# Setup work rescheduled: FP8 weight transpose and output-bias product moved in PSUM and in time, third statistics group split, mask wait delayed

A Trainium2 kernel in raw Bass, reviewed for correctness before it was run.

## The reference

~~~python
import numpy as np
import jax
import jax.numpy as jnp
def _softmax(x, axis=-1):
    return jax.nn.softmax(x, axis=axis)
def _gelu(x):
    return jax.nn.gelu(x, approximate=True)
def _silu(x):
    return jax.nn.silu(x)
def _sigmoid(x):
    return jax.nn.sigmoid(x)
def _layernorm(x, axis=-1, eps=1e-05):
    m = jnp.mean(x, axis=axis, keepdims=True)
    v = jnp.var(x, axis=axis, keepdims=True)
    return (x - m) / jnp.sqrt(v + eps)
def _scatter_add(tgt, idx, src, axis=0):
    return tgt.at[idx].add(src)
def _segment_sum(src, seg, n):
    return jax.ops.segment_sum(src, seg, n)
kernel_name = 'mk_prb_d1_jaxref_r8_5bf8eb'
def setup_inputs(seed: int=0):
    np.random.seed(seed)
    _w = jnp.asarray
    def _L0_attn_setup():
        import jax, jax.numpy as jnp
        import numpy as np
        import math
        HIDDEN = 256
        NUM_HEADS = 16
        HEAD_SIZE = HIDDEN // NUM_HEADS
        BATCH = 2
        SEQ = 256
        key = jax.random.key(seed)
        k_x, k_wq, k_bq, k_wo, k_bo = jax.random.split(key, 5)
        scale_in = 1.0 / math.sqrt(HIDDEN)
        return {'x': jax.random.normal(k_x, (BATCH, SEQ, HIDDEN), dtype=jnp.float32), 'Wqkv': jax.random.normal(k_wq, (HIDDEN, 3 * HIDDEN), dtype=jnp.float32) * scale_in, 'bqkv': jax.random.normal(k_bq, (3 * HIDDEN,), dtype=jnp.float32) * 0.01, 'Wo': jax.random.normal(k_wo, (HIDDEN, HIDDEN), dtype=jnp.float32) * scale_in, 'bo': jax.random.normal(k_bo, (HIDDEN,), dtype=jnp.float32) * 0.01}
    _L0_attn_in = _L0_attn_setup()
    def _L0_ffn_setup():
        import jax, jax.numpy as jnp
        import numpy as np
        _FP8_DTYPE = jnp.float8_e4m3fn
        _FP8_MAX = 448.0
        key = jax.random.key(seed)
        k_x, k_w = jax.random.split(key)
        B, S, IN, OUT = (2, 1024, 256, 256)
        x = jax.random.normal(k_x, (B, S, IN), dtype=jnp.float32)
        w_f32 = jax.random.normal(k_w, (OUT, IN), dtype=jnp.float32) * 0.02
        weight = w_f32.astype(_FP8_DTYPE)
        weight_scale = jnp.asarray(1.5, dtype=jnp.float32)
        input_scale = jnp.asarray(0.75, dtype=jnp.bfloat16)
        return {'x': x, 'weight': weight, 'weight_scale': weight_scale, 'input_scale': input_scale}
    _L0_ffn_in = _L0_ffn_setup()
    _d = {'L0_attn_x': _L0_attn_in['x'], 'L0_attn_Wqkv': _L0_attn_in['Wqkv'], 'L0_attn_bqkv': _L0_attn_in['bqkv'], 'L0_attn_Wo': _L0_attn_in['Wo'], 'L0_attn_bo': _L0_attn_in['bo'], 'L0_ffn_weight': _L0_ffn_in['weight'], 'L0_ffn_weight_scale': _L0_ffn_in['weight_scale'], 'L0_ffn_input_scale': _L0_ffn_in['input_scale']}
    _x0 = _d['L0_attn_x']
    _d['L0_attn_x'] = jax.random.normal(jax.random.fold_in(jax.random.key(seed), 1), (8, 256, 256), dtype=_x0.dtype)
    del _x0
    return _d
def reference(L0_attn_x, L0_attn_Wqkv, L0_attn_bqkv, L0_attn_Wo, L0_attn_bo, L0_ffn_weight, L0_ffn_weight_scale, L0_ffn_input_scale):
    def _L0_attn_ref(x, Wqkv, bqkv, Wo, bo):
        import jax, jax.numpy as jnp
        import numpy as np
        import math
        HIDDEN = 256
        NUM_HEADS = 16
        HEAD_SIZE = HIDDEN // NUM_HEADS
        BATCH = 2
        SEQ = 256
        b, s, _ = x.shape
        kqv = x @ Wqkv + bqkv
        kqv = kqv.reshape(b, s, 3, NUM_HEADS, HEAD_SIZE)
        q = kqv[:, :, 0]
        k = kqv[:, :, 1]
        v = kqv[:, :, 2]
        scores = jnp.einsum('bsnh,btnh->bnst', k, q) / math.sqrt(HEAD_SIZE)
        ones = jnp.ones_like(scores)
        scores = jnp.triu(scores) + -10000.0 * jnp.tril(ones, k=-1)
        attn = jax.nn.softmax(scores, axis=2)
        out = jnp.einsum('bnkq,bknh->bqnh', attn, v)
        out = out.reshape(b, s, NUM_HEADS * HEAD_SIZE)
        return out @ Wo + bo
    def _L0_ffn_ref(x, weight, weight_scale, input_scale):
        import jax, jax.numpy as jnp
        import numpy as np
        _FP8_DTYPE = jnp.float8_e4m3fn
        _FP8_MAX = 448.0
        orig_dtype = x.dtype
        w = weight.astype(orig_dtype) * weight_scale.astype(orig_dtype)
        s_f32 = input_scale.astype(jnp.float32)
        x_scaled = x.astype(jnp.float32) / s_f32
        x_fp8 = jnp.clip(x_scaled, -_FP8_MAX, _FP8_MAX).astype(_FP8_DTYPE)
        x_qdq = x_fp8.astype(orig_dtype) * s_f32.astype(orig_dtype)
        return jnp.einsum('bsi,oi->bso', x_qdq, w)
    x = L0_attn_x
    xn = _layernorm(x, axis=-1)
    x = x + _L0_attn_ref(xn, L0_attn_Wqkv, L0_attn_bqkv, L0_attn_Wo, L0_attn_bo) + _L0_ffn_ref(xn, L0_ffn_weight, L0_ffn_weight_scale, L0_ffn_input_scale)
    return x
_drawn_inputs = setup_inputs
def setup_inputs(seed=0):
    import zlib
    import numpy as np
    out = dict(_drawn_inputs(seed))
    spreads = {}
    factors = {'L0_attn_bqkv': 5.51, 'L0_attn_bo': 6.672}
    for name, (base, spread) in spreads.items():
        noise = np.random.default_rng([zlib.crc32(name.encode()), seed]).standard_normal(out[name].shape)
        drawn = base * np.exp(spread * noise) if base else spread * noise
        out[name] = jnp.asarray(drawn.astype(out[name].dtype))
    for name, factor in factors.items():
        out[name] = (out[name] * factor).astype(out[name].dtype)
    return out
~~~

## The kernel before

This version passed the check below.

Parts that the change does not touch are left out, as marked.

~~~python
from contextlib import ExitStack
import concourse.bass as bass
from concourse import mybir
ALU = mybir.AluOpType
ACT = mybir.ActivationFunctionType
AX_X = mybir.AxisListType.X
BF16 = mybir.dt.bfloat16
FP16 = mybir.dt.float16
F32 = mybir.dt.float32
I32 = mybir.dt.int32
U8 = mybir.dt.uint8
U16 = mybir.dt.uint16
P = 128
B = 8
S = 256
D = 256
H = 16
HD = D // H
TB = S // P
KT = D // P
HALF = H // 2
SLOTS = 6
EPS = 1e-5
SCALE = HD ** -0.5
MASKED = -10000.0 / SCALE
FP8_MAX = 448.0
PARTS = 3
Q_BLOCKS = (0, 0, 1, 2)
K_BLOCKS = (2, 1, 0, 0)
RUN = 3 * HD
PROD = 2 * RUN
Q_READ = 112
ROW_MAX = PROD
ROW_MASK = PROD + PARTS
MB = 5
MASK_ROWS = -(-P // MB)
K_SOFT = PROD + PARTS
K_MAX = ROW_MASK + MASK_ROWS
G = 2.0 ** 24
MASK_C = 16.0
NVC = HD + 1
USES = {
# ... lines 43 to 45 left out
EARLY = B - 2
USES_BEFORE = {"A": [("k", 0), ("k", 1)], "B": [("xT", 0), ("q", 0), ("xT", 1), ("q", 1), ("v", 0)]}
FIRST, LAST = -1, B + 1
LOOP = range(2, 6)
# ... lines 50 to 86 left out
def build(nc, x, wqkv, bqkv, wo, bo, w8, w8_scale, in_scale, out):
    ctx = ExitStack()
    with ctx:
        def sb(name, shape, dt=F32):
            return ctx.enter_context(nc.sbuf_tensor(name, shape, dt))
        def psum(name, shape, dt=F32):
            return ctx.enter_context(nc.psum_tensor(name, shape, dt))
        def sem(name):
            return ctx.enter_context(nc.semaphore(name))
# ... lines 96 to 103 left out
        wqk_sb = sb("wqk_sb", [P, KT, 2 * D])
        wo_sb = sb("wo_sb", [P, KT, D])
        bqk_row = sb("bqk_row", [2 * KT, P])
        bqk_ordered = sb("bqk_ordered", [2 * KT, P])
        bqk_col = sb("bqk_col", [P, 2 * KT])
        bv_all = sb("bv_all", [P, D])
        bo_all = sb("bo_all", [P, D])
        bv_T = sb("bv_T", [P, KT, P])
        out_bias = sb("out_bias", [P, D])
        w8_raw = sb("w8_raw", [P, KT, D], U8)
        w8_wide = sb("w8_wide", [P, KT, D], U16)
        w8_mag = sb("w8_mag", [P, KT, D], U16)
        w8_sign = sb("w8_sign", [P, KT, D], U16)
        w8_bits = sb("w8_bits", [P, KT, D], U16)
        w8_bf = sb("w8_bf", [P, KT, D], BF16)
        w8T = sb("w8T", [P, KT, D], BF16)
        in_scale_bf = sb("in_scale_bf", [P, 1], BF16)
        in_scale_f = sb("in_scale_f", [P, 1])
# ... lines 122 to 124 left out
        NT = B * TB
# ... lines 126 to 166 left out
        scratch = {qk: nc.dram_tensor(f"{qk}_scratch", (2, 2, rows, HALF, S), BF16, kind="Internal").ap()
                   for qk, rows in (("q", q_rows), ("k", HD * len(K_BLOCKS)))}
        ps1 = psum("ps1", [P, 1024])
        ps2 = psum("ps2", [P, 1024])
        pso = psum("pso", [P, 2, 2, S])
        bank = {"A": psum("bankA", [P, 512]), "B": psum("bankB", [P, 512])}
        AT = {"q": (0, 1, 2), "k": (2, 1, 0)}
        x_landed = [sem(f"x{g}_landed") for g in range(3)]
        w_landed, bqk_landed, ffn_landed = sem("w_landed"), sem("bqk_landed"), sem("ffn_landed")
        wv_landed, proj_landed = sem("wv_landed"), sem("proj_landed")
        passed = sem("passed")
        floor_ready = sem("floor_ready")
        const_ready, pool_chain = sem("const_ready"), sem("pool_chain")
        w_ordered = sem("w_ordered")
        mask_landed = sem("mask_landed")
        init_dve = sem("init_dve")
        bqk_ready, bqk_mm, bqk_col_ready = sem("bqk_ready"), sem("bqk_mm"), sem("bqk_col_ready")
        v_ones_ready = sem("v_ones_ready")
        bias_mm, bv_T_ready, out_bias_ready = sem("bias_mm"), sem("bv_T_ready"), sem("out_bias_ready")
        std_ready = sem("std_ready")
        dve_chain, w8_mm, w8T_ready = sem("dve_chain"), sem("w8_mm"), sem("w8T_ready")
        w8_ready = sem("w8_ready")
        xn_ready, xT_mm, xT_ready = sem("xn_ready"), sem("xT_mm"), sem("xT_ready")
# ... lines 190 to 213 left out
        STACK_DMAS = 4
        SPILL_DMAS = 4
        WARM_UP = 18
        MASK_DMAS = 8
        CONSTS = 3
        X_GROUPS = ((0, TB), (TB, 2 * TB), (2 * TB, B * TB))
# ... lines 220 to 229 left out
        def _(sp):
            for par in range(2):
                sp.sem_inc(out_landed[par], 16)
            def load_x(g):
                lo, hi = X_GROUPS[g]
                sp.dma_start(x_all[:, lo:hi, :], x_tok[:, lo:hi, :]).then_inc(x_landed[g], 16)
            w_in = wqkv.rearrange("(k p) n -> p k n", p=P)
            load_x(0)
            sp.dma_start(wqkv_sb[:, :, 0:2 * D], w_in[:, :, 0:2 * D]).then_inc(w_landed, 16)
            sp.dma_start(bqk_row[:], bqkv[0:2 * D].rearrange("(m p) -> m p", p=P)).then_inc(bqk_landed, 16)
            load_x(1)
            for t, src in ((in_scale_bf[:], in_scale.partition_broadcast(P)),
                           (w8_scale_f[:], w8_scale.partition_broadcast(P)),
                           (w8_raw[:], w8.bitcast(U8).rearrange("(k p) n -> p k n", p=P))):
                sp.dma_start(t, src).then_inc(ffn_landed, 16)
            sp.dma_start(wqkv_sb[:, :, 2 * D:], w_in[:, :, 2 * D:]).then_inc(wv_landed, 16)
            sp.dma_start(bv_all[:], bqkv[2 * D:3 * D].partition_broadcast(P)).then_inc(wv_landed, 16)
            load_x(2)
            sp.dma_start(bo_all[:], bo.partition_broadcast(P)).then_inc(proj_landed, 16)
            sp.dma_start(wo_sb[:], wo.rearrange("(k p) n -> p k n", p=P)).then_inc(proj_landed, 16)
            again = Q_READ - ROW_MAX
            sp.wait_ge(const_ready, CONSTS)
            for par in range(2):
                fixed = [(scratch["q"][par, half, HD * len(Q_BLOCKS):], fixed_q[0:again]) for half in range(2)]
                fixed += [(k_stack[ROW_MAX:K_MAX, par], fixed_k[:]), (q_stack[Q_READ:K_MAX, par], fixed_q[again:])]
                for dst, rows in fixed:
                    r, heads = rows.shape[0], dst.shape[1]
                    sp.dma_start(dst, rows.rearrange("r t p -> r (t p)").unsqueeze(1).to_broadcast([r, heads, S])).then_inc(mask_landed, 16)
            sp.wait_ge(mask_landed, MASK_DMAS * 16)
            def spill(b, par, qk, first):
                j = "qk".index(qk)
                if first:
                    wait(sp, part1_ready, 2 * b + j + 1, passed)
                    for half in range(2):
                        wait(sp, stack_landed[half], 16 * STACK_DMAS * (b - 1), passed)
                else:
                    wait(sp, split_ready, 2 * b + j + 1, passed)
                blocks = (Q_BLOCKS, K_BLOCKS)[j]
                at = [i for i, part in enumerate(blocks) if (part == 0) == first]
                src = parts[qk][:, par, AT[qk][0]] if first else parts[qk][:, par, 1:3] if qk == "q" else parts[qk][:, par, 0:2]
                for half in range(2):
                    rows = scratch[qk][par, half, HD * at[0]:HD * at[-1] + HD]
                    s = src[:, half].unsqueeze(1).to_broadcast([P, 2, S]) if first else src[:, :, half]
                    sp.dma_start(rows.rearrange("(i d) h t -> (d h) i t", i=2), s).then_inc(spilled[j], 16)
            def stack(b, par, half):
                wait(sp, ph2_mm, SLOTS * (b - 2) + 3 * half + 3, passed)
                heads = slice(HALF * half, HALF * half + HALF)
                for j, (stack_sb, qk, runs) in enumerate(((q_stack, "q", ((0, 0, RUN), (RUN, HD, Q_READ - RUN))),
                                                          (k_stack, "k", ((0, HD, RUN), (RUN, 0, RUN))))):
                    wait(sp, spilled[j], 16 * SPILL_DMAS * (b + 1), passed)
                    for to, at, rows in runs:
                        sp.dma_start(stack_sb[to:to + rows, par, heads, :],
                                     scratch[qk][par, half, at:at + rows]).then_inc(stack_landed[half], 16)
            def max_to_stack(b, par, half):
                wait(sp, max_rows_ready, 2 * b + half + 1, passed)
                sp.dma_start(q_stack[ROW_MAX:ROW_MASK, par, HALF * half:HALF * half + HALF, :],
                             max_rows[:, half, :]).then_inc(max_landed[half], 16)
            def run(st):
# ... lines 288 to 290 left out
                if st.has(-2):
                    wait(sp, y_ready, n - 1, passed)
                    sp.dma_start(out[bass.ds(n - 2, 1)].rearrange("b (t p) d -> p (b t) d", p=P),
                                 y[:, p]).then_inc(out_landed[p], 16)
                if st.does("max_h1"):
                    max_to_stack(n, p, 1)
                if st.does("xT"):
                    for first in (True, False):
                        spill(n + 2, p, "q", first)
                        spill(n + 2, p, "k", first)
                    stack(n + 2, p, 0)
                if st.has(1):
                    max_to_stack(n + 1, 1 - p, 0)
                if st.does("xT"):
                    stack(n + 2, p, 1)
            for b in range(2):
                for first in (True, False):
                    spill(b, b, "q", first)
                    spill(b, b, "k", first)
                stack(b, b, 0)
                stack(b, b, 1)
            all_steps(sp, run)
            for par in range(2):
                sp.wait_ge(out_landed[par], 16 + 16 * B // 2)
        @block.gpsimd
        def _(pool):
            steps = [0]
            def link(ins):
                steps[0] += 1
                ins.then_inc(pool_chain, 1)
                pool.wait_ge(pool_chain, steps[0])
            pool.memset(ident[:], 0.0)
            pool.memset(later[:], 1.0)
            pool.memset(ones[:], 1.0)
            pool.memset(fixed_q[:], 0.0)
            link(pool.memset(fixed_k[:], 0.0))
            link(pool.affine_select(out=ident[:], in_=ident[:], compare_op=ALU.not_equal, fill=1.0,
                                    base=0, pattern=[[-1, P]], channel_multiplier=1))
            pool.tensor_copy(ident_bf[:], ident[:]).then_inc(const_ready, 1)
            link(pool.memset(fixed_k[0:PARTS], 1.0))
            link(pool.affine_select(out=fixed_q[:], in_=fixed_q[:], compare_op=ALU.is_ge, fill=G,
                                    base=MB * PARTS, pattern=[[0, TB], [1, P]], channel_multiplier=-MB))
            for j in range(MB):
                link(pool.affine_select(out=fixed_q[:], in_=fixed_q[:], compare_op=ALU.not_equal, fill=G ** -j,
                                        base=MB * PARTS - j, pattern=[[0, TB], [1, P]], channel_multiplier=-MB))
                ins = pool.affine_select(out=fixed_k[:], in_=fixed_k[:], compare_op=ALU.not_equal,
                                         fill=-MASK_C * G ** j,
                                         base=MB * PARTS - j, pattern=[[0, TB], [1, P]], channel_multiplier=-MB)
                if j < MB - 1:
                    link(ins)
            ins.then_inc(const_ready, 1)
            pool.affine_select(out=later[:], in_=later[:], compare_op=ALU.is_gt, fill=0.0,
                               base=0, pattern=[[-1, P]], channel_multiplier=1).then_inc(const_ready, 1)
            link(pool.memset(neg_floor[:], -MASKED))
            pool.affine_select(out=neg_floor[:, TB - 1], in_=neg_floor[:, TB - 1], compare_op=ALU.not_equal,
                               fill=3.0e38, base=-(P - 1), pattern=[[0, HALF]],
# ... lines 347 to 360 left out
            def round_x(b, par):
                wait(pool, quant_dve, 4 * b + 4, passed)
                pool.tensor_tensor(x_sum[:], x_clip[:, par], x_big[:, par], ALU.add).then_inc(quant_pool, 1)
                wait(pool, quant_pool, 2 * b + 1, passed)
                wait(pool, ffn_mm, b - 1, passed)
                pool.tensor_tensor(xq[:, par], x_sum[:], x_big[:, par], ALU.subtract).then_inc(quant_pool, 1)
            def residual(b):
                wait(pool, y1_ready, b, passed)
                pool.tensor_tensor(xb[:], x_all[:, bass.ds(TB * b, TB), :],
                                   out_bias[:].unsqueeze(1).to_broadcast([P, TB, D]),
                                   ALU.add).then_inc(xb_ready, 1)
            def run(st):
                n, p = st.n, st.par
# ... lines 374 to 383 left out
                if st.has(0):
                    causal(n, 3)
                if st.has(1) and st.like > FIRST:
                    round_x(n + 1, 1 - p)
                if st.has(0):
                    causal(n, 4)
                if st.has(1) and st.like > FIRST:
                    residual(n + 1)
                if st.has(0):
                    causal(n, 5)
            pool.wait_ge(split_ready, 2)
            for qk in "qk":
                split(pool, 1, 1, qk)
            pool.wait_ge(out_bias_ready, 1)
            for g in range(3):
                pool.wait_ge(x_landed[g], 16)
# ... lines 400 to 402 left out
        def _(act):
            def square_roots(g):
                lo, hi = X_GROUPS[g]
                act.wait_ge(init_dve, 2 * g + 1)
                act.activation(std[:, lo:hi], var_eps[:, lo:hi], ACT.Sqrt).then_inc(std_ready, 1)
            def exponentials(st, b, i):
                c = SLOTS * b + i
                act.wait_ge(ph2_mm, c + 1)
                wait(act, pv_mm, c - 1)
                ps = ps1 if st.like == B - 1 and i % 2 else ps2
                act.activation(probs[:, i % 2, :], ps[:], ACT.Exp, scale=SCALE).then_inc(exp_done, 1)
            def part1(b, par, qk, bk):
# ... lines 415 to 427 left out
            def o_out(b, half):
                c = 2 * b + half
                act.wait_ge(pv_mm, SLOTS * b + 3 * half + 3)
                wait(act, o_mm, c - 1)
                act.activation(o_raw[:, half], pso[:, half], ACT.Copy).then_inc(o_raw_ready, 1)
            def oT_out(b, half, bk):
                c = 2 * b + half
# ... lines 435 to 500 left out
            act.wait_ge(v_ones_ready, 1)
            values_out(0, 0)
            square_roots(2)
            all_steps(act, run)
        @block.vector
        def _(dve):
            steps = [0]
            def link(ins, s=dve_chain):
                steps[0] += 1
                ins.then_inc(s, 1)
                dve.wait_ge(s, steps[0])
            def moments(lo, hi):
                for t in range(lo, hi):
                    ins = dve.bn_stats(stats[:, t, :], x_all[:, t, :])
                return ins
            def statistics(g):
                lo, hi = X_GROUPS[g]
                for t in range(lo, hi):
                    ins = dve.bn_aggr(mean_var[:, t, :], stats[:, t, :])
                link(ins)
                dve.tensor_scalar(var_eps[:, lo:hi], mean_var[:, lo:hi, 1], EPS, None, ALU.add).then_inc(init_dve, 1)
                dve.wait_ge(std_ready, g + 1)
                link(dve.reciprocal(rstd0[:, lo:hi], std[:, lo:hi]))
                link(dve.tensor_tensor(rstd_sq[:, lo:hi], rstd0[:, lo:hi], rstd0[:, lo:hi], ALU.mult))
                link(dve.tensor_tensor(rstd_e[:, lo:hi], rstd_sq[:, lo:hi], var_eps[:, lo:hi], ALU.mult))
                link(dve.tensor_scalar(rstd_f[:, lo:hi], rstd_e[:, lo:hi], -0.5, 1.5, ALU.mult, ALU.add))
                dve.tensor_tensor(rstd[:, lo:hi], rstd0[:, lo:hi], rstd_f[:, lo:hi], ALU.mult).then_inc(init_dve, 1)
                dve.wait_ge(init_dve, 2 * g + 2)
            def normalise(b, par):
                wait(dve, xT_mm, b - 1)
                for t in range(TB):
                    i = TB * b + t
                    ins = dve.tensor_scalar(xn[:, par, t, :], x_all[:, bass.ds(i, 1), :].rearrange("p t d -> p (t d)"),
                                            mean_var[:, bass.ds(i, 1), 0], rstd[:, bass.ds(i, 1)],
                                            ALU.subtract, ALU.mult)
                ins.then_inc(xn_ready, 1)
            def scales():
                dve.wait_ge(ffn_landed, 3 * 16)
                link(dve.tensor_copy(in_scale_f[:], in_scale_bf[:]))
                dve.tensor_tensor(ffn_scale[:], in_scale_f[:], w8_scale_f[:], ALU.mult)
                link(dve.reciprocal(inv_in_scale[:], in_scale_f[:]))
            def fp8_weight():
                link(dve.tensor_copy(w8_wide[:], w8_raw[:]))
                dve.tensor_scalar(w8_mag[:], w8_wide[:], 0x7F, 7, ALU.bitwise_and, ALU.logical_shift_left)
                link(dve.tensor_scalar(w8_sign[:], w8_wide[:], 0x80, 8, ALU.bitwise_and, ALU.logical_shift_left))
                link(dve.tensor_tensor(w8_bits[:], w8_mag[:], w8_sign[:], ALU.bitwise_or))
                dve.tensor_scalar(w8_bf[:], w8_bits[:].bitcast(FP16), 256.0, None, ALU.mult).then_inc(w8_ready, 1)
            def clip_x(b, par):
                dve.wait_ge(xT_ready, b + 1)
                dve.tensor_scalar(x_over[:], xT[:, par], inv_in_scale[:, 0:1], FP8_MAX,
                                  ALU.mult, ALU.min).then_inc(quant_dve, 1)
                dve.wait_ge(quant_dve, 4 * b + 1)
                wait(dve, quant_pool, 2 * (b - 1))
                dve.tensor_scalar(x_clip[:, par], x_over[:], -FP8_MAX, None, ALU.max).then_inc(quant_dve, 1)
                dve.wait_ge(quant_dve, 4 * b + 2)
                dve.tensor_scalar(x_exp[:].bitcast(I32), x_clip[:, par].bitcast(I32), 0x7F800000, None,
                                  ALU.bitwise_and).then_inc(quant_dve, 1)
                dve.wait_ge(quant_dve, 4 * b + 3)
                dve.tensor_scalar(x_big[:, par], x_exp[:], 2.0 ** -6, 1.5 * 2.0 ** 20, ALU.max, ALU.mult).then_inc(quant_dve, 1)
            def maxima(st, b, i):
                half, j = i // 3, i % 3
                dve.wait_ge(ph1_mm, SLOTS * b + i + 1)
                ps = ps2 if st.like == FIRST and i % 2 else ps1
                if j == 0:
                    src, dst = ps[:].rearrange("p (h s) -> p h s", h=HALF), row_max[:, half, 0, :]
# ... lines 566 to 568 left out
            def negate_and_split(b, half):
                c = 2 * b + half
                at = SLOTS * c
                dve.wait_ge(max_done, SLOTS * b + 3 * half + 3)
                wait(dve, e_ready, c - 1)
                dve.scalar_tensor_tensor(out=neg_max[:, half], in0=row_max[:, half], scalar=-1.0,
                                         in1=neg_floor[:], op0=ALU.mult, op1=ALU.min).then_inc(neg_step, 1)
                dve.wait_ge(neg_step, at + 1)
                wait(dve, max_mm, c - 1)
                dve.tensor_copy(neg_parts[:, half, :, 0, :], neg_max[:, half]).then_inc(neg_step, 1)
                dve.tensor_scalar(e_arg[:, half], neg_max[:, half], MASKED, 0.0, ALU.add, ALU.min).then_inc(neg_step, 1)
                dve.wait_ge(neg_step, at + 2)
                dve.tensor_tensor(neg_r1[:, half], neg_max[:, half], neg_parts[:, half, :, 0, :],
                                  ALU.subtract).then_inc(neg_step, 1)
                dve.wait_ge(neg_step, at + 4)
                dve.tensor_copy(neg_parts[:, half, :, 1, :], neg_r1[:, half]).then_inc(neg_step, 1)
                dve.wait_ge(neg_step, at + 5)
                dve.tensor_tensor(neg_parts[:, half, :, 2, :], neg_r1[:, half], neg_parts[:, half, :, 1, :],
                                  ALU.subtract).then_inc(neg_step, 1)
            def rest1(b, par, qk, bk):
# ... lines 589 to 591 left out
                for half in range(2):
                    ins = dve.scalar_tensor_tensor(out=rest[qk][:, half, :], in0=bank[bk][:, half * S:half * S + S],
                                                   scalar=bqk_col[:, KT * j + half:KT * j + half + 1],
                                                   in1=parts[qk][:, par, AT[qk][0], half, :], op0=ALU.add, op1=ALU.subtract)
                ins.then_inc(rest_ready, 1)
            def masked_part(b, par, half, bk):
# ... lines 598 to 604 left out
            def sum_o(b, half, bk):
# ... lines 606 to 608 left out
                dve.tensor_tensor(o_sum[:, half], bank[bk][:].rearrange("p (h d) -> p h d", h=H)[:, :, 0:NVC],
                                  o_masked[:, half], ALU.add).then_inc(norm_step, 1)
            def divide_o(b, half):
                c = 2 * b + half
# ... lines 613 to 619 left out
            def run(st):
                n, p = st.n, st.par
                if st.does("xT") and st.like > 0:
                    normalise(n + 2, p)
                if st.has(-2):
                    b = n - 2
                    dve.wait_ge(proj_mm, b + 1)
                    wait(dve, out_landed[p], 8 * (b - p) + 16)
                    src = pso[:, 0] if st.like == B + 1 else bank["A"][:].rearrange("p (t d) -> p t d", t=TB)
                    dve.tensor_tensor(y[:, p], src, y1[:, p],
                                      ALU.add).then_inc(y_ready, 1)
                if st.has(1):
                    maxima(st, n + 1, 0)
                if st.does("max_h1"):
                    negate_and_split(n, 1)
                if st.has(1):
                    maxima(st, n + 1, 1)
                if st.has(1) and st.like > FIRST:
                    clip_x(n + 1, 1 - p)
                if st.does("xT"):
                    rest1(n + 2, p, "q", "B")
                if st.has(1):
                    maxima(st, n + 1, 2)
                if st.does("xT"):
                    rest1(n + 2, p, "k", "A")
                if st.has(-1):
                    masked_part(n - 1, 1 - p, 1, "B")
                if st.has(1):
                    negate_and_split(n + 1, 0)
                if st.like == FIRST:
                    normalise(2, 0)
                if st.has(-1):
                    sum_o(n - 1, 1, "A")
                if st.has(1):
                    maxima(st, n + 1, 3)
                if st.has(-1):
                    divide_o(n - 1, 1)
                if st.has(0):
                    dve.wait_ge(ffn_mm, n + 1)
                    dve.wait_ge(xb_ready, n + 1)
                    dve.scalar_tensor_tensor(out=y1[:, p], in0=bank["A"][:].rearrange("p (t d) -> p t d", t=TB),
                                             scalar=ffn_scale[:, 0:1], in1=xb[:], op0=ALU.mult, op1=ALU.add).then_inc(y1_ready, 1)
                if st.has(1):
                    maxima(st, n + 1, 4)
                if st.has(0):
                    masked_part(n, p, 0, "B")
                if st.has(1):
                    maxima(st, n + 1, 5)
                if st.like == FIRST:
                    clip_x(0, 0)
                if st.like == EARLY:
                    negate_and_split(n + 1, 1)
                if st.has(0):
                    sum_o(n, 0, "B")
                    divide_o(n, 0)
            for g in range(2):
                dve.wait_ge(x_landed[g], 16)
                link(moments(*X_GROUPS[g]))
                statistics(g)
                normalise(g, g)
                if g == 0:
                    dve.wait_ge(bqk_landed, 16)
                    dve.tensor_copy(bqk_ordered[:].rearrange("m (d h) -> m d h", d=HD),
                                    bqk_row[:].rearrange("m (h d) -> m d h", d=HD)).then_inc(bqk_ready, 1)
            dve.wait_ge(bqk_mm, 1)
            dve.tensor_copy(bqk_col[:], ps1[:, 0:2 * KT]).then_inc(bqk_col_ready, 1)
            scales()
            dve.wait_ge(bqk_col_ready, 1)
            at, last = X_GROUPS[2]
            rest1(0, 0, "q", "B")
            split(dve, 0, 0, "q")
            dve.wait_ge(x_landed[2], 16)
            moments(at, at + 3)
            rest1(0, 0, "k", "A")
            split(dve, 0, 0, "k")
            moments(at + 3, at + 5)
            rest1(1, 1, "q", "B")
            moments(at + 5, at + 8)
            rest1(1, 1, "k", "A")
            link(moments(at + 8, last))
            fp8_weight()
            dve.wait_ge(bias_mm, 1)
            dve.tensor_copy(bv_T[:], pso[:, 0, 0].rearrange("p (k m) -> p k m", k=KT)).then_inc(bv_T_ready, 1)
            statistics(2)
            dve.wait_ge(w8_mm, 1)
            dve.tensor_copy(w8T[:], ps2[:].bitcast(BF16)[:, 0:KT * D].rearrange("p (k o) -> p k o", k=KT)).then_inc(w8T_ready, 1)
            dve.wait_ge(bias_mm, 2)
            dve.wait_ge(proj_landed, 2 * 16)
            dve.tensor_tensor(out_bias[:], pso[:, 1, 0], bo_all[:], ALU.add).then_inc(out_bias_ready, 1)
            dve.wait_ge(floor_ready, 1)
            all_steps(dve, run)
        @block.tensor
        def _(pe):
            def take(st, bk, name):
                if st is None:
                    before = taken[bk][-1] if taken[bk] else None
                    taken[bk].append((name, sum(who == name for who, _ in taken[bk])))
                else:
                    before = st.use_before(bk, name)
                if before:
                    who, b = before
                    s, per_batch, count = read[who]
                    pe.wait_ge(s, per_batch * b + count)
                return bank[bk]
            taken = {"A": [], "B": []}
            def phase1(st, b, par, i):
                half, j = i // 3, i % 3
                c = SLOTS * b + i
                if st.like == FIRST:
                    ps = (ps1, ps2)[i % 2]
                    wait(pe, max_done, c - 1)
                else:
# ... lines 732 to 747 left out
            def phase2(st, b, par, i):
                half, j = i // 3, i % 3
                if st.like == B - 1:
                    ps = (ps2, ps1)[i % 2]
                    pe.wait_ge(max_done, SLOTS * B)
                    if i == 1:
                        pe.wait_ge(max_rows_ready, 2 * B)
                    pe.wait_ge(exp_done, SLOTS * b + max(i - 1, 0))
                else:
                    ps = ps2
                    wait(pe, exp_done, SLOTS * b + i)
                if j == 0:
# ... lines 760 to 764 left out
                                       q_stack[0:K_SOFT, par, hh, :], start=True, stop=True)
                else:
                    for h in range(HALF):
                        hh = HALF * half + h
                        mm = pe.matmul(ps[:, h * P:h * P + P], k_stack[0:K_SOFT, par, hh, P:S],
                                       q_stack[0:K_SOFT, par, hh, P:S], start=True, stop=True)
                mm.then_inc(ph2_mm, 1)
            def values(st, b, par, i):
                half, j = i // 3, i % 3
                pe.wait_ge(causal_done, SLOTS * b + i + 1)
                if j == 0:
                    wait(pe, o_raw_ready, 2 * (b - 1) + half + 1)
                    if half == 0:
                        pe.wait_ge(v_ready, b + 1)
                    if st.like == 0:
                        pe.wait_ge(out_bias_ready, 1)
                pr = probs[:, i % 2, :]
                if j < 2:
                    for q in range(4):
                        mm = pe.matmul(pso[32 * q:32 * q + 32, half, j, :], v_sb[:, par, 0, HALF * half + 4 * j + q, :],
                                       pr[:, q * S:q * S + S], start=(j == 0), stop=False, skip_group_check=True)
                else:
                    for g in range(2):
                        for q in range(4):
                            h = 4 * g + q
                            mm = pe.matmul(pso[32 * q:32 * q + 32, half, g, P:S], v_sb[:, par, 1, HALF * half + h, :],
                                           pr[:, h * P:h * P + P], start=False, stop=True, skip_group_check=True)
                mm.then_inc(pv_mm, 1)
            def transpose_x(st, b, par):
                pe.wait_ge(xn_ready, b + 1)
                dst = take(st, "B", "xT")
# ... lines 796 to 818 left out
            def transpose_max(st, b, half, bk):
                pe.wait_ge(neg_step, 6 * (2 * b + half) + 6)
                dst = take(st, bk, f"max_h{half}").ap().bitcast(BF16)
                for t in range(TB):
                    mm = pe.transpose(dst[0:PARTS * HALF, t * P:t * P + P],
                                      neg_parts[:, half, t].rearrange("p r h -> p (r h)"), ident_bf[:])
                mm.then_inc(max_mm, 1)
            def suffix(st, b, par, half):
# ... lines 827 to 833 left out
            def transpose_o(st, b, half, bk):
                pe.wait_ge(o_raw_ready, 2 * b + half + 1)
                dst = take(st, bk, f"o{half}")
                for t in range(TB):
                    for g in range(2):
                        at = (2 * t + g) * P
                        mm = pe.transpose(dst[:, at:at + P], o_raw[:, half, g, t * P:t * P + P], ident[:])
                mm.then_inc(o_mm, 1)
            def transpose_norm_o(st, b, half):
# ... lines 843 to 861 left out
            def project_o(st, b, k):
                pe.wait_ge(oT_ready, 2 * b + k + 1)
                if st.like == B:
                    dst = pso[:, 0].rearrange("p g t -> p (g t)")
                elif k == 0:
                    dst = take(st, "A", "proj")
                else:
                    dst = bank["A"]
                for t in range(TB):
                    mm = pe.matmul(dst[:, t * D:t * D + D], oT[:, k, t * P:t * P + P], wo_sb[:, k],
                                   start=(k == 0 and t == 0), stop=(k == KT - 1), skip_group_check=True)
                if k == KT - 1:
                    mm.then_inc(proj_mm, 1)
            def transpose_max_early(b):
                pe.wait_ge(neg_step, 6 * (2 * b + 1) + 6)
                dst = ps1[:].bitcast(BF16)
                for t in range(TB):
                    mm = pe.transpose(dst[0:PARTS * HALF, t * P:t * P + P],
                                      neg_parts[:, 1, t].rearrange("p r h -> p (r h)"), ident_bf[:])
                mm.then_inc(max_mm, 1)
            for k in range(KT):
                mm = pe.transpose(pso[:, 0, 0, k * P:k * P + P], bv_all[:, k * P:k * P + P], ident[:])
            mm.then_inc(bias_mm, 1)
            pe.wait_ge(bv_T_ready, 1)
            pe.wait_ge(proj_landed, 2 * 16)
            for k in range(KT):
                mm = pe.matmul(pso[:, 1, 0], bv_T[:, k], wo_sb[:, k], start=(k == 0), stop=(k == KT - 1))
            mm.then_inc(bias_mm, 1)
            pe.wait_ge(w8_ready, 1)
            for k in range(KT):
                for o in range(KT):
                    mm = pe.transpose(ps2[:].bitcast(BF16)[:, k * D + o * P:k * D + o * P + P], w8_bf[:, o, k * P:k * P + P], ident_bf[:])
            mm.then_inc(w8_mm, 1)
            pe.wait_ge(mask_landed, MASK_DMAS * 16)
            pe.wait_ge(w8T_ready, 1)
            pe.wait_ge(const_ready, CONSTS)
            def run(st):
                n, p = st.n, st.par
                for i in range(SLOTS):
                    if st.has(1):
                        phase1(st, n + 1, 1 - p, i)
                        if i == (4 if st.like == FIRST else 5):
                            transpose_max(st, n + 1, 0, "B")
                    if st.has(0) and st.like < B - 1:
                        phase2(st, n, p, i)
                    elif st.has(0):
                        for j in ((0, 1) if i == 0 else (i + 1,) if i + 1 < SLOTS else ()):
                            phase2(st, n, p, j)
                    if i > 0 and st.has(0):
                        values(st, n, p, i - 1)
                    if st.like == B and i == 0:
                        suffix(st, n - 1, 1 - p, 1)
                    if i == 0 and st.has(-1):
                        values(st, n - 1, 1 - p, SLOTS - 1)
                    if i == 0:
                        if st.has(-1):
                            transpose_norm_o(st, n - 1, 0)
# ... lines 919 to 927 left out
                    elif i == 2:
                        if st.does("xT"):
                            project_qk(st, n + 2, p, "k", "A")
                        if st.has(-1) and st.like < B:
                            suffix(st, n - 1, 1 - p, 1)
                    elif i == 3:
# ... lines 934 to 937 left out
                        if st.has(0):
                            pe.wait_ge(quant_pool, 2 * n + 2)
                            tokens_by(take(st, "A", "ffn"), xq[:, p], w8T[:]).then_inc(ffn_mm, 1)
                    elif i == 4:
                        if st.has(0):
# ... lines 943 to 955 left out
_INS = ["L0_attn_x", "L0_attn_Wqkv", "L0_attn_bqkv", "L0_attn_Wo", "L0_attn_bo", "L0_ffn_weight",
        "L0_ffn_weight_scale", "L0_ffn_input_scale"]
def kernel(**inputs):
# ... lines 959 to 964 left out
    for name in _INS:
        a = _np.ascontiguousarray(inputs[name])
        arrays[f"in_{name}_dram"] = a
        args.append(nc.dram_tensor(f"in_{name}_dram", a.shape, _mybir.dt.from_np(a.dtype), kind="ExternalInput").ap())
    args.append(nc.dram_tensor("out_0_dram", (B, S, D), _mybir.dt.float32, kind="ExternalOutput").ap())
# ... lines 970 to 973 left out
~~~

## The change

The change shortens the stretch before the first attention scores. The mask wait on the SP queue moves behind batch 0's spills. The inverse standard deviation of group 2, the copy of the transposed FP8 weight and the output-bias product move into the first pipeline step. The weight transpose leaves `ps2` for the unused half of `pso[:, 0]`, so `phase1` can start in `ps2` without waiting for `w8T_ready`. The `w8T_ready` wait moves to the first `values` call, where it protects `pso`.

~~~diff
--- before.py
+++ after.py
@@ -254,9 +254,8 @@
                 fixed += [(k_stack[ROW_MAX:K_MAX, par], fixed_k[:]), (q_stack[Q_READ:K_MAX, par], fixed_q[again:])]
                 for dst, rows in fixed:
                     r, heads = rows.shape[0], dst.shape[1]
                     sp.dma_start(dst, rows.rearrange("r t p -> r (t p)").unsqueeze(1).to_broadcast([r, heads, S])).then_inc(mask_landed, 16)
-            sp.wait_ge(mask_landed, MASK_DMAS * 16)
             def spill(b, par, qk, first):
                 j = "qk".index(qk)
                 if first:
                     wait(sp, part1_ready, 2 * b + j + 1, passed)
@@ -306,8 +305,10 @@
             for b in range(2):
                 for first in (True, False):
                     spill(b, b, "q", first)
                     spill(b, b, "k", first)
+                if b == 0:
+                    sp.wait_ge(mask_landed, MASK_DMAS * 16)
                 stack(b, b, 0)
                 stack(b, b, 1)
             all_steps(sp, run)
             for par in range(2):
@@ -512,14 +513,16 @@
             def moments(lo, hi):
                 for t in range(lo, hi):
                     ins = dve.bn_stats(stats[:, t, :], x_all[:, t, :])
                 return ins
-            def statistics(g):
+            def variances(g):
                 lo, hi = X_GROUPS[g]
                 for t in range(lo, hi):
                     ins = dve.bn_aggr(mean_var[:, t, :], stats[:, t, :])
                 link(ins)
                 dve.tensor_scalar(var_eps[:, lo:hi], mean_var[:, lo:hi, 1], EPS, None, ALU.add).then_inc(init_dve, 1)
+            def inverse_std(g):
+                lo, hi = X_GROUPS[g]
                 dve.wait_ge(std_ready, g + 1)
                 link(dve.reciprocal(rstd0[:, lo:hi], std[:, lo:hi]))
                 link(dve.tensor_tensor(rstd_sq[:, lo:hi], rstd0[:, lo:hi], rstd0[:, lo:hi], ALU.mult))
                 link(dve.tensor_tensor(rstd_e[:, lo:hi], rstd_sq[:, lo:hi], var_eps[:, lo:hi], ALU.mult))
@@ -538,12 +541,13 @@
                 dve.wait_ge(ffn_landed, 3 * 16)
                 link(dve.tensor_copy(in_scale_f[:], in_scale_bf[:]))
                 dve.tensor_tensor(ffn_scale[:], in_scale_f[:], w8_scale_f[:], ALU.mult)
                 link(dve.reciprocal(inv_in_scale[:], in_scale_f[:]))
-            def fp8_weight():
+            def fp8_weight_fields():
                 link(dve.tensor_copy(w8_wide[:], w8_raw[:]))
                 dve.tensor_scalar(w8_mag[:], w8_wide[:], 0x7F, 7, ALU.bitwise_and, ALU.logical_shift_left)
                 link(dve.tensor_scalar(w8_sign[:], w8_wide[:], 0x80, 8, ALU.bitwise_and, ALU.logical_shift_left))
+            def fp8_weight():
                 link(dve.tensor_tensor(w8_bits[:], w8_mag[:], w8_sign[:], ALU.bitwise_or))
                 dve.tensor_scalar(w8_bf[:], w8_bits[:].bitcast(FP16), 256.0, None, ALU.mult).then_inc(w8_ready, 1)
             def clip_x(b, par):
                 dve.wait_ge(xT_ready, b + 1)
@@ -646,8 +650,9 @@
                     masked_part(n - 1, 1 - p, 1, "B")
                 if st.has(1):
                     negate_and_split(n + 1, 0)
                 if st.like == FIRST:
+                    inverse_std(2)
                     normalise(2, 0)
                 if st.has(-1):
                     sum_o(n - 1, 1, "A")
                 if st.has(1):
@@ -665,8 +670,13 @@
                     masked_part(n, p, 0, "B")
                 if st.has(1):
                     maxima(st, n + 1, 5)
                 if st.like == FIRST:
+                    dve.wait_ge(w8_mm, 1)
+                    dve.tensor_copy(w8T[:], pso[:, 0, 1].bitcast(BF16).rearrange("p (k o) -> p k o", k=KT)).then_inc(w8T_ready, 1)
+                    dve.wait_ge(bias_mm, 2)
+                    dve.wait_ge(proj_landed, 2 * 16)
+                    dve.tensor_tensor(out_bias[:], pso[:, 1, 0], bo_all[:], ALU.add).then_inc(out_bias_ready, 1)
                     clip_x(0, 0)
                 if st.like == EARLY:
                     negate_and_split(n + 1, 1)
                 if st.has(0):
@@ -674,17 +684,19 @@
                     divide_o(n, 0)
             for g in range(2):
                 dve.wait_ge(x_landed[g], 16)
                 link(moments(*X_GROUPS[g]))
-                statistics(g)
+                variances(g)
+                inverse_std(g)
                 normalise(g, g)
                 if g == 0:
                     dve.wait_ge(bqk_landed, 16)
                     dve.tensor_copy(bqk_ordered[:].rearrange("m (d h) -> m d h", d=HD),
                                     bqk_row[:].rearrange("m (h d) -> m d h", d=HD)).then_inc(bqk_ready, 1)
             dve.wait_ge(bqk_mm, 1)
             dve.tensor_copy(bqk_col[:], ps1[:, 0:2 * KT]).then_inc(bqk_col_ready, 1)
             scales()
+            fp8_weight_fields()
             dve.wait_ge(bqk_col_ready, 1)
             at, last = X_GROUPS[2]
             rest1(0, 0, "q", "B")
             split(dve, 0, 0, "q")
@@ -695,18 +707,13 @@
             moments(at + 3, at + 5)
             rest1(1, 1, "q", "B")
             moments(at + 5, at + 8)
             rest1(1, 1, "k", "A")
-            link(moments(at + 8, last))
             fp8_weight()
             dve.wait_ge(bias_mm, 1)
             dve.tensor_copy(bv_T[:], pso[:, 0, 0].rearrange("p (k m) -> p k m", k=KT)).then_inc(bv_T_ready, 1)
-            statistics(2)
-            dve.wait_ge(w8_mm, 1)
-            dve.tensor_copy(w8T[:], ps2[:].bitcast(BF16)[:, 0:KT * D].rearrange("p (k o) -> p k o", k=KT)).then_inc(w8T_ready, 1)
-            dve.wait_ge(bias_mm, 2)
-            dve.wait_ge(proj_landed, 2 * 16)
-            dve.tensor_tensor(out_bias[:], pso[:, 1, 0], bo_all[:], ALU.add).then_inc(out_bias_ready, 1)
+            link(moments(at + 8, last))
+            variances(2)
             dve.wait_ge(floor_ready, 1)
             all_steps(dve, run)
         @block.tensor
         def _(pe):
@@ -776,8 +783,9 @@
                     wait(pe, o_raw_ready, 2 * (b - 1) + half + 1)
                     if half == 0:
                         pe.wait_ge(v_ready, b + 1)
                     if st.like == 0:
+                        pe.wait_ge(w8T_ready, 1)
                         pe.wait_ge(out_bias_ready, 1)
                 pr = probs[:, i % 2, :]
                 if j < 2:
                     for q in range(4):
@@ -881,26 +889,28 @@
                 mm.then_inc(max_mm, 1)
             for k in range(KT):
                 mm = pe.transpose(pso[:, 0, 0, k * P:k * P + P], bv_all[:, k * P:k * P + P], ident[:])
             mm.then_inc(bias_mm, 1)
-            pe.wait_ge(bv_T_ready, 1)
-            pe.wait_ge(proj_landed, 2 * 16)
-            for k in range(KT):
-                mm = pe.matmul(pso[:, 1, 0], bv_T[:, k], wo_sb[:, k], start=(k == 0), stop=(k == KT - 1))
-            mm.then_inc(bias_mm, 1)
             pe.wait_ge(w8_ready, 1)
             for k in range(KT):
                 for o in range(KT):
-                    mm = pe.transpose(ps2[:].bitcast(BF16)[:, k * D + o * P:k * D + o * P + P], w8_bf[:, o, k * P:k * P + P], ident_bf[:])
+                    mm = pe.transpose(pso[:, 0, 1].bitcast(BF16)[:, k * D + o * P:k * D + o * P + P], w8_bf[:, o, k * P:k * P + P], ident_bf[:])
             mm.then_inc(w8_mm, 1)
             pe.wait_ge(mask_landed, MASK_DMAS * 16)
-            pe.wait_ge(w8T_ready, 1)
             pe.wait_ge(const_ready, CONSTS)
+            def bias_product():
+                pe.wait_ge(bv_T_ready, 1)
+                pe.wait_ge(proj_landed, 2 * 16)
+                for k in range(KT):
+                    mm = pe.matmul(pso[:, 1, 0], bv_T[:, k], wo_sb[:, k], start=(k == 0), stop=(k == KT - 1))
+                mm.then_inc(bias_mm, 1)
             def run(st):
                 n, p = st.n, st.par
                 for i in range(SLOTS):
                     if st.has(1):
                         phase1(st, n + 1, 1 - p, i)
+                        if st.like == FIRST and i == 1:
+                            bias_product()
                         if i == (4 if st.like == FIRST else 5):
                             transpose_max(st, n + 1, 0, "B")
                     if st.has(0) and st.like < B - 1:
                         phase2(st, n, p, i)
~~~

## The check

The check is the build for the chip, then a run in the instruction-level simulator with its race detector on. The run must end, and the outputs must be finite and agree with the reference within bounds. The ways it can end:

A. it passes
B. a data race: two accesses to the same memory (SBUF, PSUM or DRAM) that nothing orders, a PSUM bank conflict among them
C. a semaphore race: a wait that different increments can meet, or an increment or clear that is not ordered with a wait and can change what the wait sees
D. deadlock or hang: instructions wait on each other for ever, whether the build finds the cycle, the simulator stops, or the run times out
E. NaN or inf turns up in an output or on the way
F. wrong values: finite, but they differ from the reference by more than the check allows
G. a read of memory that was never written or still holds another tile's data, or an access out of bounds
H. the build refuses the kernel: no space, an operand or instruction that the hardware rules do not allow, or a check of the builder such as low-precision accumulation
I. the chip stops the program with an error

## The review, before the run

**PSUM, `pso`: least trusted.** `pso` is `[P, 2, 2, S]` fp32, so `pso[:, 0]` is 2 × 256 × 4 = 2048 bytes, exactly one bank, and `pso[:, 1]` is the next. `pso[:, 0, 0]` (bias transpose) and `pso[:, 0, 1]` (new home of the weight transpose) are the two halves of one bank, on all 128 partitions.

Tensor engine order is now: bias transposes into `pso[:, 0, 0]`, `bias_mm` = 1, `pe.wait_ge(w8_ready, 1)`, then four bf16 transposes into `pso[:, 0, 1]`.

Vector engine order is: `fp8_weight()`, whose last instruction raises `w8_ready`, then `dve.wait_ge(bias_mm, 1)`, then `dve.tensor_copy(bv_T[:], pso[:, 0, 0]...)`.

The increment that releases the transposes therefore comes before the read of `pso[:, 0, 0]`. Nothing between `w8_ready` and the transposes waits for `bv_T_ready`. That wait used to stand ahead of them and has moved into `bias_product()`, which runs in the first step after the transposes.

By the VectorE cycle table the copy lasts roughly (120 + 256)/0.96 ≈ 390 ns, and the transposes start in the same interval. If the tensor engine is the late one, `bias_mm` wakes the copy just as the tensor engine goes on to the weight transposes, and they still overlap.

The bytes are disjoint, but the Trainium skill's PSUM page says a TensorE write and a VectorE read of one bank and quadrant collide even at disjoint columns. The old code used `ps2` for the weight and waited for `bv_T_ready`, so it had neither problem. A `bv_T_ready` wait before the weight transposes would close this.

**Other PSUM use, safe.**
- `bias_product` accumulates in `pso[:, 1, 0]`, the other bank, with `start` at k = 0. The `out_bias` read waits for `bias_mm` 2.
- `values` at step 0 waits for `w8T_ready` and `out_bias_ready` before it overwrites `pso`. `bv_T_ready` was already waited for in `bias_product`.
- `ps2` no longer holds the weight, so `phase1` slot 1 needs no `w8T_ready`.
- The first use of `w8T`, by the ffn at i == 3 of step 0, follows that wait at i == 1.

**Counts.**
- `init_dve` runs 1, 2, 3, 4, 5 in the preamble and 6 in the first step. `square_roots(2)` waits for 5, and `inverse_std(2)` ends at 6, before `normalise(2, 0)`.
- `std_ready` 3 needs variances already issued.
- `bias_mm` reaches 2 and `w8_mm` 1, each from one engine.
- `link` counts in program order, and the first step is static (`LOOP = range(2, 6)`), so `inverse_std(2)` is emitted once.

**Deadlock.** The vector engine's late waits need `bias_mm` 2, given after `phase1` slot 1, and `w8_mm`, given in the preamble. `phase1` in the first step waits for neither `w8T_ready` nor `out_bias_ready`. Pool waits longer for `out_bias_ready`, but the vector engine's visible first-step work needs nothing from Pool after that wait. No cycle is visible.

**SP mask wait.** The mask DMAs write scratch rows 64 to 79, `q_stack` from 112 and `k_stack` from 96. Spills write scratch rows 0 to 63, so they may overlap in time. `stack` reads query rows 16 to 79, after `sp.wait_ge(mask_landed, MASK_DMAS * 16)`. The counts agree: 2 × 4 DMAs × 16 = 128.

**SBUF and numerics.** `fp8_weight_fields` follows `scales`, which waits for all three ffn loads. `w8_mag` is finished under the link on `w8_sign`. The last moments are linked before `variances(2)`. Arithmetic is unchanged.

**Shapes.** `pso[:, 0, 1].bitcast(BF16)` gives 512 elements, equal to KT × D. A size-changing bitcast of an offset slice is new here, which leaves a small build risk.

Chances: A 0.14, B 0.77, C 0.02, D 0.02, E 0.01, F 0.01, G 0.01, H 0.02, I 0.00.
Forecast: B.

## The result

The version failed with a data race.

~~~text
PsumBankConflict: PSUM bank conflict (core 0): PE WRITE(pso) and the earlier DVE READ(pso) both use PSUM bank 4, partitions 0-31, and nothing orders them: the earlier instruction is DVE instruction #55 and engine PE is only synchronized with DVE instructions through #54. Two engines may not access one 2048-byte PSUM bank within the same 32-partition quadrant at the same time, reads included and whether or not their bytes overlap (here partitions 0-127 on DVE and 0-127 on PE): the bank is one single-ported RAM per partition and the hardware does not arbitrate. On trn2 the NEFF runs to completion and NRT reports TRAINIUM_NC_ERROR_TYPE_PSUM_COLLISION (NRT_EXEC_COMPLETED_WITH_ERR, code 1004), a colliding read can return corrupted data and a colliding Activation or DVE write is mostly dropped; measured for every pairing of a PE write, an Activation read or write and a DVE read or write in one block, clean across quadrants and across banks. Order the two with a semaphore wait, or put them on different banks. (neuron-cc's scheduler fences such pairs, in a pass concourse does not run; Tile serializes the accesses to each PSUM bank.)
Prior Instruction I-1278 : DVE TensorCopy wait:S[bias_mm]>=1 out=[dt.float32@bv_T_set:[[256, 128], [1, 256]]] in=[dt.float32@pso_set:[[1024, 128], [1, 256]]]  update:S[bv_T_ready]++1
Current Instruction I-2136 :  PE Matmult wait:S[w8_ready]>=1 out=[dt.bfloat16@pso_set+512:[[2048, 128], [1, 128]]] in=[dt.bfloat16@ident_bf_set:[[128, 128], [1, 128]], dt.bfloat16@w8_bf_set:[[512, 128], [1, 128]]] start_tensor_calc=True stop_tensor_calc=True is_transpose=True tile_size=(128, 128) tile_position=(0, 0) 
~~~

## The repair

A later version passed the same check. Against the failing version:

~~~diff
--- before.py
+++ after.py
@@ -885,18 +885,19 @@
                 dst = ps1[:].bitcast(BF16)
                 for t in range(TB):
                     mm = pe.transpose(dst[0:PARTS * HALF, t * P:t * P + P],
                                       neg_parts[:, 1, t].rearrange("p r h -> p (r h)"), ident_bf[:])
                 mm.then_inc(max_mm, 1)
             for k in range(KT):
                 mm = pe.transpose(pso[:, 0, 0, k * P:k * P + P], bv_all[:, k * P:k * P + P], ident[:])
             mm.then_inc(bias_mm, 1)
             pe.wait_ge(w8_ready, 1)
+            pe.wait_ge(bv_T_ready, 1)
             for k in range(KT):
                 for o in range(KT):
                     mm = pe.transpose(pso[:, 0, 1].bitcast(BF16)[:, k * D + o * P:k * D + o * P + P], w8_bf[:, o, k * P:k * P + P], ident_bf[:])
             mm.then_inc(w8_mm, 1)
             pe.wait_ge(mask_landed, MASK_DMAS * 16)
             pe.wait_ge(const_ready, CONSTS)
             def bias_product():
                 pe.wait_ge(bv_T_ready, 1)
                 pe.wait_ge(proj_landed, 2 * 16)
~~~

## Why

**The fault.** `pso` is `psum("pso", [P, 2, 2, S])`, so in each partition `pso[:, 0]` is 2 × 256 × 4 = 2048 bytes, one bank. `pso[:, 0, 0]` is its lower 1024 bytes and `pso[:, 0, 1]` its upper 1024.

The tensor engine transposes `bv_all` into `pso[:, 0, 0]` and raises `bias_mm` to 1. The vector engine then runs `dve.tensor_copy(bv_T[:], pso[:, 0, 0]...)`, which waits for `bias_mm` 1 and raises `bv_T_ready`.

Before the change, the tensor engine waited for `bv_T_ready`, issued the bias product, and only then transposed the weight, into `ps2`. Two things kept the weight transposes away from the copy: a different bank and a completed read. The change removed both. The weight transposes moved to `pso[:, 0, 1]`, and `pe.wait_ge(bv_T_ready, 1)` moved into `bias_product()`, which is called in the first step, after those transposes.

**How the message arises.** What remained in front of the transposes was `pe.wait_ge(w8_ready, 1)`. `w8_ready` is raised by the last instruction of `fp8_weight()`, and the `bv_T` copy comes directly after that call. The wait therefore covers the vector engine up to the instruction before the copy. This fits the tool's figures: the read is "DVE instruction #55" and PE is "only synchronized with DVE instructions through #54".

The printed operands agree. The read is `pso_set:[[1024, 128], [1, 256]]`, bytes 0 to 1023. The write is `bfloat16@pso_set+512`, which begins at 512 × 2 = 1024 bytes, with 128 elements: the first weight block. No byte is shared. The conflict is over the bank, which the tool numbers 4; that fits `ps1` and `ps2`, declared first, at two banks each.

**The repair.** One line is added, `pe.wait_ge(bv_T_ready, 1)`, between `pe.wait_ge(w8_ready, 1)` and the transposes. `bv_T_ready` is incremented by the copy itself, so the tensor engine cannot start the weight transposes into bank 4 until that read is complete. This is a real order between the two instructions, so it cures the fault. It cannot close a cycle: beyond `w8_ready`, which the tensor engine already waits for, the copy needs only `bias_mm` 1, which the tensor engine gives earlier in its program.

The `w8_ready` wait stays as the order for the contents of `w8_bf`. The wait inside `bias_product()` is now already met when it is reached, and harmless.

**Not involved.** The split of `statistics`, the split of `fp8_weight`, the moved mask wait on SP, the later `out_bias` and the `w8T_ready` wait in `values` all stand unchanged in the version that passed.

Moving the transposes to `pso[:, 1, 1]` instead would put them in the bank of `bias_product()`. The `w8T` copy stands after `maxima(st, n + 1, 5)`, whose wait on `ph1_mm` is for a `phase1` slot that the tensor engine issues after `bias_product()`, so the printed code shows an order between those two accesses; this placement was not run.

The evidence does not settle how long the two accesses would overlap in time, nor what the added wait costs.

## On a chip

Yes, if the two accesses overlap in time. The Trainium skill's PSUM page reports that a TensorE write and a VectorE read of one bank and quadrant raise `PSUM_COLLISION` (status 1004) even at disjoint columns, and that colliding reads mostly get wrong data, which here would reach `bv_T` and through it `out_bias`. No chip run of this kernel is shown, so whether they would meet on every run is open.

## The review in hindsight

The review was right and named the exact pair. The deciding step was to place the signal against the read in program order: "The increment that releases the transposes therefore comes before the read of `pso[:, 0, 0]`." Combined with the byte count showing that both halves of `pso[:, 0]` are one 2048-byte bank, that left nothing to order the two. It also proposed the wait that the repair adds.

One step claimed more than it showed. The phrases "the transposes start in the same interval" and "they still overlap" are statements about timing, supported only by an estimate of the copy's length. The case did not need them, since the missing order is enough for the detector.

The build risk it gave the size-changing bitcast did not come true: the same slice stands in the version that passed.

## What to carry to other kernels

When a change moves a result into the unused part of a PSUM tensor, work out the bank in bytes and list every engine still reading or writing that bank; disjoint columns do not make it safe. When a wait moves later in an engine's program, recheck each instruction it used to stand in front of. A semaphore raised by the instruction just before a read does not cover the read: the writer needs an increment that cannot fire before the read is complete, such as one attached to the read itself.
